# A change to a kernel

A Trainium2 kernel in Tile. Each change is traced through the code before it is run; then its result is given, and at the end why.

## The inputs

The reference program's inputs, by name, type and shape:

~~~text
L0_attn_x: float32 [8, 512, 128]
L0_attn_W_q: float32 [128, 128]
L0_attn_b_q: float32 [128]
L0_attn_W_k: float32 [128, 128]
L0_attn_b_k: float32 [128]
L0_attn_W_v: float32 [128, 128]
L0_attn_b_v: float32 [128]
L0_attn_W_o: float32 [128, 128]
L0_attn_b_o: float32 [128]
L0_attn_rel_k_table: float32 [5, 8]
L0_attn_rel_v_table: float32 [5, 8]
L0_ffn_Wqkv: float32 [6, 128, 3072]
L0_ffn_q_scale: float32 [6, 64]
L0_ffn_k_scale: float32 [6, 64]
L0_ffn_Wo: float32 [6, 1024, 128]
L0_ffn_ln_g: float32 [6, 128]
L0_ffn_ln_b: float32 [6, 128]
L0_ffn_W1: float32 [6, 128, 682]
L0_ffn_b1: float32 [6, 682]
L0_ffn_W2: float32 [6, 341, 128]
L0_ffn_b2: float32 [6, 128]
~~~

## The kernel

This version passes the check below. Parts that the changes do not touch are left out, as marked.

~~~python
import math
from contextlib import ExitStack
import numpy as np
import concourse.bass as bass
import concourse.tile as tile
from concourse import mybir
from concourse._compat import with_exitstack
from concourse.masks import make_identity
F32 = mybir.dt.float32
F32R = mybir.dt.float32r
BF16 = mybir.dt.bfloat16
I32 = mybir.dt.int32
AF = mybir.ActivationFunctionType
ALU = mybir.AluOpType
AX = mybir.AxisListType
PSUM = bass.MemoryType.PSUM
P = 128
B, S, E = 8, 512, 128
NT = S // P
NEG = -1.0e30
AH, AD = 16, 8
VW = AH * (AD + 1) + 32 - (AD + 1)
INV = 1.0 / math.sqrt(AD)
PSA = (2, 3, 2)
LEAD = 55
LAG = 3
OFF = (-34, -19, -13, -12, -9, -1, 6, 7, 3, 3, -3, 14, 27, -23)
ENG = dict(ou="A", qs="V", ks="V", mask="P", p6=7)
EARLY = (1, 2)
EARLY_N = 17
DEPTH = 6
H, D = 16, 64
INNER = H * D
W = 32
ORDERS = (
    "p0 p1 v0 f s0 w2 + p2 f p3 q0 f f q1 s1 w2 k0 v1 w1 a0 r a1 w1 k1 v2 v3",
    "p0 s0 w2 p1 p2 v0 q0 f p3 f + f q1 s1 w2 k0 v1 w1 a0 r a1 w1 k1 v2 v3 f",
    "p0 p1 s0 w2 v0 v1 f p2 q0 q1 p3 s1 w2 k0 w1 + a0 r a1 w1 k1 v2 v3",
    "p0 p1 s0 w2 v0 f p2 q0 + q1 p3 v1 s1 w2 k0 w1 a0 r a1 w1 k1 v2 v3",
)
PSB = (2, 6)
VAR = {'Z': '', 'N': '', 'C': '0', 'D': 0, 'hl': 'P', 'xl': 'P', 'fl': 'P', 'v': 'AAAA', 'q': 'AA', 'k': 'AA', 'pr': 'P', 'R5': 0, 'lo2': 'V'}
NW = P // W
QK_SCALE = 8.0
DFF = int(E * 4 * 2 / 3)
FCH = [(c, min(P, DFF - c)) for c in range(0, DFF, P)]
LN_EPS = 1e-5
LATE = ((slice(0, E // 2), 0), (slice(E // 2, E), 1))
RSQRT = float(0x5F3759DF)
def rsqrt(nc, y, x, t, s=None):
    v = nc.vector
    v.tensor_scalar(y.bitcast(I32), x.bitcast(I32), -0.5, RSQRT, ALU.mult, ALU.add)
    v.tensor_mul(t, x, y)
    v.tensor_mul(t, t, y)
    if s is None:
        v.scalar_tensor_tensor(t, t, -10 / 3, t, ALU.add, ALU.mult)
    else:
        v.tensor_scalar_add(s, t, -10 / 3)
        v.tensor_mul(t, t, s)
    v.scalar_tensor_tensor(y, t, 5.0, y, ALU.add, ALU.mult)
    v.tensor_mul(t, x, y)
    v.scalar_tensor_tensor(t, t, -0.5 * (3 / 8) ** 3, y, ALU.mult, ALU.mult)
    v.scalar_tensor_tensor(y, t, 1.5 * (3 / 8), y, ALU.add, ALU.mult)
@with_exitstack
def kernel_body(ctx: ExitStack, tc: tile.TileContext, i: dict, out: bass.AP):
    nc = tc.nc
    const = ctx.enter_context(tc.tile_pool(name="const", bufs=1))
    state = ctx.enter_context(tc.tile_pool(name="state", bufs=1))
    ident = const.tile([P, P], F32, name="ident")
    make_identity(nc, ident)
    ident_b = const.tile([P, P], BF16, name="ident_b")
    nc.vector.tensor_copy(ident_b, ident)
    xt = state.tile([P, B, S + 1], F32, name="xt")
    nc.vector.memset(xt[:, :, 0:1], 0.0)
    spare = {}
    layers = local_layers(tc, i, ident, ident_b, xt, out, spare)
    rel_attention(tc, i, ident, ident_b, xt, out, layers, spare)
    for _ in layers:
        pass
@with_exitstack
def rel_attention(ctx: ExitStack, tc, i, ident, ident_b, xt, out, layers, spare):
    nc = tc.nc
    cp = ctx.enter_context(tc.tile_pool(name="a_const", bufs=1))
    p2 = ctx.enter_context(tc.tile_pool(name="a_p2", bufs=2))
    p6 = ctx.enter_context(tc.tile_pool(name="a_p6", bufs=ENG["p6"]))
    p9 = ctx.enter_context(tc.tile_pool(name="a_p9", bufs=9))
    ps_e = ctx.enter_context(tc.tile_pool(name="a_e", bufs=PSA[1], space=PSUM))
    ps_t = ctx.enter_context(tc.tile_pool(name="a_t", bufs=PSA[2], space=PSUM))
    ps_o = ctx.enter_context(tc.tile_pool(name="a_o", bufs=1, space=PSUM))
    spare["pool"] = ps_t
    before = ExitStack()
    bp = before.enter_context(tc.tile_pool(name="a_before", bufs=2, side="right"))
    ps_s = before.enter_context(tc.tile_pool(name="a_s", bufs=PSA[0], space=PSUM, side="right"))
    work = {}
    def rows(x, b):
        return x[b].rearrange("(t p) e -> p t e", p=P)
    def fetch(b):
        x = p2.tile([P, NT, E], F32, name="a_x", bufs=1)
        nc.sync.dma_start(out=x, in_=rows(i["x"], b))
        work[b] = {"x": x, "own": [], "v": [], "kv": [], "q": [], "mx": {}, "p": {}}
    def fetch_again(b):
        x = work[b]["x"] = p2.tile([P, NT, E], F32, name="a_res", bufs=1)
        nc.sync.dma_start(out=x, in_=rows(i["x"], b))
        nc.gpsimd.tensor_add(x, x, bias["o"].unsqueeze(1).to_broadcast([P, NT, E]))
    fetch(0)
    weights = cp.tile([P, 4 * E], F32, name="a_weights")
    nc.scalar.dma_start(out=weights, in_=i["a_weights"])
    wqkv, wo = weights[:, : 3 * E], weights[:, 3 * E :]
    given = cp.tile([P, 4 * E + 6 * AD], F32, name="a_biases")
    nc.sync.dma_start(out=given, in_=i["a_biases"].partition_broadcast(P))
    bias = {n: given[:, k * E : (k + 1) * E] for k, n in enumerate("qkvo")}
    for k, n in enumerate(("k0", "k1", "k2", "v0", "v1", "v2")):
        bias[n] = bp.tile([P, E], F32, name=f"a_bias_{n}", bufs=1)
        nc.gpsimd.tensor_add(
            bias[n].rearrange("p (h d) -> p h d", d=AD),
            bias[n[0]].rearrange("p (h d) -> p h d", d=AD),
            given[:, 4 * E + k * AD : 4 * E + (k + 1) * AD]
            .unsqueeze(1)
            .to_broadcast([P, AH, AD]),
        )
    masks = p2.tile([P, 2 * (P + 1) + 1], F32, name="a_masks", tag="a_res", bufs=1)
    nc.scalar.dma_start(out=masks, in_=i["a_masks"])
    masks_b = cp.tile([P, 2 * (P + 1)], BF16, name="a_masks_b")
    nc.gpsimd.tensor_copy(masks_b, masks[:, : 2 * (P + 1)])
    mask, maskT = masks_b[:, : P + 1], masks_b[:, P + 1 :]
    first = cp.tile([P, 1], F32, name="a_first")
    nc.gpsimd.tensor_copy(first, masks[:, 2 * (P + 1) :])
    last = (B - 1) % 3
    qz, kTs = [], []
    for n in range(3):
        pool = cp if n == last else bp
        qz.append(pool.tile([P, 4, 4, S], F32R, name=f"a_qz{n}", bufs=1))
        kTs.append(pool.tile([P, 4, S], F32R, name=f"a_kT{n}", bufs=1))
    qs, ks = [], []
    for n in range(2):
        t = bp.tile([P, AH, 32], F32, name=f"a_qs{n}", bufs=1)
        nc.gpsimd.memset(t[:, :, 3 * AD :], 0.0)
        qs.append(t)
    for n in range(2):
        t = bp.tile([P, AH, 32], F32, name=f"a_ks{n}", bufs=1)
        nc.gpsimd.memset(t[:, :, 3 * AD :], 0.0)
        nc.gpsimd.memset(t[:, :, 3 * AD : 3 * AD + 2], 1.0)
        ks.append(t)
    vs = [cp.tile([P, NT, VW], F32, name=f"a_v{n}") for n in range(2)]
    xT = bp.tile([P, S + 1], F32, name="a_xT", bufs=1)
    nc.gpsimd.memset(xT[:, 0:1], 0.0)
    zero = bp.tile([P, 1], F32, name="a_zero", bufs=1)
    nc.gpsimd.memset(zero, 0.0)
    def clear(n):
        for j in range(4):
            for g in range(4):
                if n == 1:
                    nc.scalar.copy(qz[n][:, j, g], zero.to_broadcast([P, S]))
                    continue
                engine = nc.vector if n == 0 and g % 2 else nc.gpsimd
                engine.memset(qz[n][:, j, g].bitcast(F32), 0.0)
    def clear_values():
        for v in vs:
            nc.gpsimd.memset(v, 0.0)
            nc.gpsimd.memset(v[:, :, AD : AH * (AD + 1) : AD + 1], 1.0)
    def of_head(v, t):
        return v[:, t, : AH * (AD + 1)].rearrange("p (h d) -> p h d", d=AD + 1)[:, :, 0:AD]
    def heads(t):
        return t.rearrange("p (h d) -> p h d", d=AD)
    def wide(t):
        return t.unsqueeze(2).to_broadcast([P, AH, AD])
    def twice(t):
        return heads(t).unsqueeze(2).to_broadcast([P, AH, 2, AD])
    def turn(src):
        tr = ps_t.tile([P, 4, P], F32, name="a_turn_ps", tag="t")
        for g in range(4):
            nc.tensor.transpose(
                tr[:, g, :], src[:, 4 * g : 4 * g + 4, :].rearrange("p h r -> p (h r)"), ident
            )
        return tr
    def norm(b):
        x = work[b]["x"]
        bn = bp.tile([P, NT, 6], F32, name="a_bn")
        mv = bp.tile([P, NT, 2], F32, name="a_mv")
# ... lines 180 to 182 left out
        var = bp.tile([P, NT], F32, name="a_var")
        nc.vector.tensor_scalar_add(var, mv[:, :, 1], LN_EPS)
        rstd = bp.tile([P, NT], F32, name="a_rstd")
        rsqrt(nc, rstd, var, bp.tile([P, NT], F32, name="a_rt"))
# ... lines 187 to 190 left out
    def turn_x(b):
        tr = ps_t.tile([P, NT, P], F32, name="a_xn_ps", tag="t")
        for t in range(NT):
            nc.tensor.transpose(tr[:, t, :], work[b]["x"][:, t, :], ident)
        nc.scalar.copy(xT[:, 1 : S + 1], tr.rearrange("p t q -> p (t q)"))
        for r, c in LATE:
            nc.scalar.copy(xt[r, b, c : c + S], tr[r])
    def project(b, t):
        w = work[b]
        ps = ps_t.tile([P, 3, E], F32, name="a_tok_ps", tag="t")
        nc.tensor.matmul(
            ps.rearrange("p a e -> p (a e)"),
            lhsT=xT[:, 1 + t * P : 1 + (t + 1) * P],
            rhs=wqkv,
            start=True,
            stop=True,
        )
        ps1 = ps_t.tile([P, 2, E], F32, name="a_tok1_ps", tag="t")
        nc.tensor.matmul(
            ps1.rearrange("p a e -> p (a e)"),
            lhsT=xT[:, t * P : (t + 1) * P],
            rhs=wqkv[:, E:],
            start=True,
            stop=True,
        )
        q = bp.tile([P, E], F32, name="a_q", bufs=3)
        nc.vector.tensor_add(q, ps[:, 0, :], bias["q"])
        k0 = bp.tile([P, E], F32, name="a_k0")
        nc.vector.tensor_add(k0, ps[:, 1, :], bias["k0"])
        kv = bp.tile([P, 2, E], F32, name="a_kv", bufs=4)
        nc.scalar.copy(kv, ps[:, 1:3, :])
        kv1 = bp.tile([P, 2, E], F32, name="a_kv1", bufs=4)
        nc.scalar.copy(kv1, ps1)
        w["kv"].append((kv, kv1))
        qr, kr = qs[t % 2], ks[t % 2]
        hi = qr[:, :, 0 : 2 * AD].rearrange("p h (a d) -> p h a d", a=2)
        nc.scalar.copy(hi.bitcast(F32R), twice(q))
        (nc.gpsimd if ENG["qs"]=="P" else nc.vector).tensor_sub(qr[:, :, 2 * AD : 3 * AD].bitcast(F32R), heads(q), qr[:, :, 0:AD])
        hi = kr[:, :, 0 : 4 * AD].rearrange("p h (a d) -> p h a d", a=4)[:, :, 0:3:2, :]
        nc.scalar.copy(hi.bitcast(F32R), twice(k0))
        (nc.gpsimd if ENG["ks"]=="P" else nc.vector).tensor_sub(kr[:, :, AD : 2 * AD].bitcast(F32R), heads(k0), kr[:, :, 0:AD])
        w["q"].append(q)
    def own(b, t):
        w = work[b]
        q, (kv, kv1) = w["q"][t], w["kv"][t]
        k1 = bp.tile([P, E], F32, name="a_k1", bufs=1)
        k2 = bp.tile([P, E], F32, name="a_k2", bufs=1)
        nc.gpsimd.tensor_add(k1, kv1[:, 0, :], bias["k1"])
        nc.gpsimd.tensor_add(k2, kv[:, 0, :], bias["k2"])
        s = p9.tile([P, 2, AH], F32, name="a_s")
        nc.gpsimd.tensor_mul(k1, k1, q)
        nc.gpsimd.tensor_mul(k2, k2, q)
        nc.vector.tensor_reduce(s[:, 0, :], heads(k1), AX.X, ALU.add)
        nc.vector.tensor_reduce(s[:, 1, :], heads(k2), AX.X, ALU.add)
        if t == 0:
            nc.vector.tensor_scalar_add(s[:, 0, :], s[:, 0, :], first)
        w["own"].append(s)
    def turn_q(b, t):
        q = bp.tile([P, 4, P], F32, name="a_qT", bufs=1)
        nc.scalar.copy(q.bitcast(F32R), turn(qs[t % 2]))
        for j in range(4):
            r = slice(32 * j, 32 * j + 32)
            nc.sync.dma_start(
                out=qz[b % 3][r, j, :, t * P : (t + 1) * P].bitcast(F32), in_=q[r]
            )
    def turn_k(b, t):
        w = work[b]
        if t == 0:
            w["kT"] = kTs[b % 3]
        nc.scalar.copy(w["kT"][:, :, t * P : (t + 1) * P], turn(ks[t % 2]))
    def maxima(b, t, g):
        w = work[b]
        if g == 0:
            w["mx"][t] = bp.tile([P, AH], F32, name="a_mx")
        n = (t + 1) * P
        m = {1: 4, 2: 2, 3: 1, 4: 1}[t + 1]
        first_key = max(t * P - 1, 0)
        width = n - first_key
        for j in range(0, 4, m):
            sc = ps_s.tile([P, S], F32, name="a_sc_ps")
            sc = sc[:, : m * n].rearrange("p (a k) -> p a k", a=m)
            nc.tensor.matmul(
                sc[:, :, first_key:],
                lhsT=ident_b,
                rhs=mask[:, P + 1 - width :].unsqueeze(1).to_broadcast([P, m, width]),
                start=True,
                stop=False,
                skip_group_check=True,
            )
            for a in range(m):
                nc.tensor.matmul(
                    sc[:, a, :],
                    lhsT=qz[b % 3][:, j + a, g, t * P : n],
                    rhs=w["kT"][:, g, :n],
                    start=False,
                    stop=a == m - 1,
                    skip_group_check=True,
                )
            h = 4 * g + j
            nc.vector.reduce_max(w["mx"][t][:, h : h + m], sc, axis=AX.X)
            yield
    def take_off(b, t):
        w = work[b]
        s, mx = w["own"][t], w["mx"].pop(t)
        nc.vector.tensor_max(mx, mx, s[:, 0, :])
        nc.vector.tensor_max(mx, mx, s[:, 1, :])
        nm = bp.tile([P, AH], F32, name="a_nm")
        nc.vector.tensor_scalar_mul(nm, mx, -1.0)
        parts = w["parts"] = bp.tile([P, 4, 2, 4], F32, name="a_parts")
        hi, lo = (parts[:, :, n, :].rearrange("p j g -> p g j") for n in range(2))
        of = nm.rearrange("p (g j) -> p g j", j=4)
        nc.vector.tensor_copy(hi.bitcast(F32R), of)
        nc.vector.tensor_sub(lo.bitcast(F32R), of, hi)
        nc.vector.tensor_add(s, s, nm.unsqueeze(1).to_broadcast([P, 2, AH]))
        nc.scalar.activation(s, s, AF.Exp, scale=INV)
    def turn_maxima(b, t):
        tr = ps_t.tile([32, P], F32, name="a_nm_ps", tag="t")
        nc.tensor.transpose(tr, work[b]["parts"].rearrange("p j r g -> p (j r g)"), ident)
        nmT = bp.tile([32, P], F32, name="a_nmT")
        nc.scalar.copy(nmT.bitcast(F32R), tr)
        for j in range(4):
            r = 32 * j + 3 * AD
            nc.sync.dma_start(
                out=qz[b % 3][r : r + 2, j, :, t * P : (t + 1) * P].bitcast(F32),
                in_=nmT[8 * j : 8 * j + 8, :],
            )
    def value(b, t):
        w = work[b]
        kv, kv1 = w["kv"][t]
        nc.gpsimd.tensor_add(of_head(vs[b % 2], t), heads(kv[:, 1, :]), heads(bias["v0"]))
        v = p9.tile([P, E], F32, name="a_vo")
        v1 = bp.tile([P, E], F32, name="a_v1", bufs=1)
        s = w["own"][t]
        nc.gpsimd.tensor_add(v, kv1[:, 1, :], bias["v1"])
        nc.gpsimd.tensor_add(v1, kv[:, 1, :], bias["v2"])
        nc.gpsimd.tensor_mul(heads(v), heads(v), wide(s[:, 0, :]))
        nc.gpsimd.tensor_mul(heads(v1), heads(v1), wide(s[:, 1, :]))
        nc.gpsimd.tensor_add(v, v, v1)
        w["v"].append(v)
    def exponentials(b, g, c):
        w = work[b]
        n = S - c * P
        m = {4: 1, 3: 1, 2: 2, 1: 4}[NT - c]
        width = min(n, P + 1)
        prs = w["p"][g, c] = []
        for j in range(0, 4, m):
            ps = ps_e.tile([P, S], F32, name="a_st_ps")
            ps = ps[:, : m * n].rearrange("p (a k) -> p a k", a=m)
            for a in range(m):
                nc.tensor.matmul(
                    ps[:, a, :],
                    lhsT=w["kT"][:, g, c * P : (c + 1) * P],
                    rhs=qz[b % 3][:, j + a, g, c * P :],
                    start=a == 0,
                    stop=a == m - 1,
                    skip_group_check=True,
                )
            pr = p6.tile([P, S], F32, name="a_p")
            pr = pr[:, : m * n].rearrange("p (a k) -> p a k", a=m)
            nc.scalar.activation(pr, ps, AF.Exp, scale=INV)
            nc.gpsimd.affine_select(
                out=pr[:, :, :width],
                in_=pr[:, :, :width],
                pattern=[[0, m], [1, width]],
                compare_op=ALU.is_ge,
                fill=0.0,
                base=-2,
                channel_multiplier=-1,
            )
            prs += [pr[:, a, :] for a in range(m)]
            yield
    def product(b, g, c):
        w = work[b]
        if (g, c) == (0, 0):
            w["sum"] = p2.tile([P, 4, S], F32, name="a_ou", bufs=1)
        if c == 0:
            w["o"] = ps_o.tile([P, S], F32, name="a_o_ps")
        o = w["o"]
        for j, pr in enumerate(w["p"].pop((g, c))):
            h = (4 * g + j) * (AD + 1)
            nc.tensor.matmul(
                o[32 * j : 32 * j + 32, c * P :],
                lhsT=vs[b % 2][:, c, h : h + 32],
                rhs=pr,
                start=(c == 0),
                stop=(c == NT - 1),
                skip_group_check=True,
            )
        if c == NT - 1:
            (nc.scalar.copy if ENG["ou"][g % len(ENG["ou"])] == "A" else nc.vector.tensor_copy)(w["sum"][:, g, :], o)
    def join(b, t):
        w = work[b]
        s, v = w["own"][t], w["v"][t]
        tr = ps_t.tile([P, 4, P], F32, name="a_ou_ps", tag="t")
        for g in range(4):
            nc.tensor.transpose(tr[:, g, :], w["sum"][:, g, t * P : (t + 1) * P], ident)
        got = tr.rearrange("p g (h d) -> p (g h) d", d=32)
        rs = p2.tile([P, AH], F32, name="a_rs")
        nc.vector.tensor_add(rs, s[:, 0, :], s[:, 1, :])
        nc.vector.tensor_add(rs, rs, got[:, :, AD])
        nc.vector.reciprocal(rs, rs)
        nc.vector.tensor_add(heads(v), got[:, :, 0:AD], heads(v))
        nc.gpsimd.tensor_mul(heads(v), heads(v), wide(rs))
    def turn_joined(b):
        w = work[b]
        tr = ps_t.tile([P, NT, P], F32, name="a_oT_ps", tag="t")
        for t in range(NT):
            nc.tensor.transpose(tr[:, t, :], w["v"][t], ident)
        w["oT"] = p2.tile([P, NT, P], F32, name="a_oT", tag="a_x", bufs=1)
        nc.scalar.copy(w["oT"], tr)
    def give(b):
        w = work.pop(b)
        y = ps_t.tile([P, NT, E], F32, name="a_y_ps", tag="t")
        for t in range(NT):
            nc.tensor.matmul(y[:, t, :], lhsT=w["oT"][:, t, :], rhs=wo, start=True, stop=True)
        x = w["x"]
        nc.vector.tensor_add(x, x, y)
        nc.sync.dma_start(out=rows(out, b), in_=x)
    units = 44
    starts = (0, 4, 12, 28)
    due = {}
    def at(u, step, *args):
        due.setdefault(u, []).append((step, args))
    for b in range(B):
        u = units * b
        if b:
            at(u - LEAD - 40, fetch, b)
        at(u - LEAD + OFF[0], norm, b)
        at(u - LEAD + OFF[13], turn_x, b)
        for t in range(NT):
            v = u - LEAD + starts[t]
            at(v + OFF[1], project, b, t)
            at(v + OFF[2], own, b, t)
            at(v + OFF[3], turn_q, b, t)
            at(v + OFF[4], turn_k, b, t)
            v = u - LEAD + (starts + (units,))[t + 1]
            at(v + OFF[5], take_off, b, t)
            at(v + OFF[6], turn_maxima, b, t)
            at(v + OFF[7], value, b, t)
            at(u + units + OFF[8] + OFF[9] * t, join, b, t)
        at(u + units + OFF[10], fetch_again, b)
        at(u + units + OFF[11], turn_joined, b)
        at(u + units + OFF[12], give, b)
        for g in range(4):
            for c, k in enumerate((4, 8, 10, 11)):
                at(u + 11 * g + k - 1 + LAG, product, b, g, c)
    u = units * (B - 1)
    at(u, before.close)
    for n in range(EARLY_N):
        at(u + EARLY[0] + EARLY[1] * n, next, layers)
    at(-LEAD + OFF[1], clear, 0)
    at(-LEAD - 8, clear_values)
    at(-LEAD - 7, clear, 1)
    at(-LEAD + 20, clear, 2)
    def maxima_of(b):
        for t in range(NT):
            for g in range(4):
                yield from maxima(b, t, g)
    def exponentials_of(b):
        for g in range(4):
            for c in range(NT):
                yield from exponentials(b, g, c)
    maxs, exps = iter(()), iter(())
    with tc.manual_schedule(engines={nc.tensor.engine}):
        for u in range(min(due), max(due) + 1):
            b, k = divmod(u, units)
            if k == 0 and 0 <= b < B:
                exps = exponentials_of(b)
            next(exps, None)
            todo = due.get(u, [])
            for step, args in todo:
                if step is product:
                    step(*args)
            b, k = divmod(u + LEAD, units)
            if k == 0 and 0 <= b < B:
                maxs = maxima_of(b)
            next(maxs, None)
            for step, args in todo:
                if step is not product:
                    step(*args)
def local_layers(tc, i, ident, ident_b, xt, out, spare):
    with ExitStack() as ctx:
        yield from steps_of_layers(ctx, tc, i, ident, ident_b, xt, out, spare)
def steps_of_layers(ctx, tc, i, ident, ident_b, xt, out, spare):
    nc = tc.nc
    def pool(name, bufs, **kw):
        return ctx.enter_context(tc.tile_pool(name=name, bufs=bufs, reuse_waits="tile", **kw))
    first = ExitStack()
    spare["qk"] = first.enter_context(
        tc.tile_pool(name="b_qk", bufs=2, reuse_waits="tile", space=PSUM, side="right")
    )
    wp = pool("b_w", 2, side="right")
    w1p = pool("b_w1", 1, side="right")
    w3p = pool("b_w3", 3, side="right")
    pq = pool("b_pq", 2, side="right")
    last = {}
    def eng(c):
        return nc.gpsimd if c == "P" else nc.vector
    def ecopy(c):
        return nc.scalar.copy if c == "A" else nc.vector.tensor_copy
    def in_turn(step):
        ins = step.ins
        if "any" in last:
            tc.add_manual_dep(
                ins,
                last["any"].name,
                mybir.DependencyInfo(mybir.DependencyClass.NoSync, mybir.DependencyReason.DATA),
                reason="one table at a time",
            )
        last["any"] = ins
    def split(hi, lo, x, lo_engine=None):
        nc.scalar.copy(hi, x)
        (lo_engine or nc.vector).tensor_sub(lo, x, hi.bitcast(F32))
    def root_tile(n):
        x = spare["pool"].tile([P, 2, n], F32, name="root_ps", tag=spare.get("tag", "t"))
        return x[:, 0], x[:, 1]
    def product(ps, lhs, rhs):
        (ah, al), (bh, bl) = lhs, rhs
        nc.tensor.matmul(ps, lhsT=ah, rhs=bh, start=True, stop=False)
        nc.tensor.matmul(ps, lhsT=ah, rhs=bl, start=False, stop=False)
        nc.tensor.matmul(ps, lhsT=al, rhs=bh, start=False, stop=True)
    def load(l):
        w = {}
        w["1"] = [p2.tile([P, 2 * DFF], F32R, name=f"w1_{k}", bufs=1) for k in ("hi", "lo")]
        for c in range(0, 2 * DFF, DFF):
            raw = wp.tile([P, DFF], F32, name="w1", tag="raw", bufs=2)
            nc.sync.dma_start(out=raw, in_=i["W1"][l, :, c : c + DFF])
            split(*(x[:, c : c + DFF] for x in w["1"]), raw)
        if VAR["D"]:
            raw = wp.tile([P, len(FCH), E], F32, name="w2", tag="raw", bufs=2)
        else:
            raw = w["2f"] = p2.tile([P, len(FCH), E], F32, name="w2", bufs=1)
        if VAR["D"]: w["2"] = [p2.tile([P, len(FCH), E], F32R, name=f"w2_{k}", bufs=1) for k in ("hi", "lo")]
        for n, (c, m) in enumerate(FCH):
            nc.sync.dma_start(out=raw[:m, n, :], in_=i["W2"][l, c : c + m, :])
        for n, (c, m) in enumerate(FCH if VAR["D"] else ()):
            split(*(x[:m, n] for x in w["2"]), raw[:m, n])
        w["g"] = p2.tile([P, 3], F32, name="wg")
        for n, k in enumerate(("ln_g", "ln_b", "b2")):
            nc.sync.dma_start(out=w["g"][:, n : n + 1], in_=i[k][l].unsqueeze(1))
        w["b1"] = p2.tile([P, 2, len(FCH)], F32, name="wb1")
        for a in range(2):
            for n, (c, m) in enumerate(FCH):
                nc.sync.dma_start(
                    out=w["b1"][:m, a, n : n + 1],
                    in_=i["b1"][l, a * DFF + c : a * DFF + c + m].unsqueeze(1),
                )
        return w
    def load_scales(l):
        sc = w1p.tile([P, 4, D], F32, name="wsc")
        nc.sync.dma_start(
            out=sc.rearrange("p a d -> p (a d)"), in_=i["scales"][l].partition_broadcast(P)
        )
        return sc
    def load_table(t, sc):
        rot = w1p.tile([P, 4, D], F32, name=f"wrot{t}")
        nc.sync.dma_start(out=rot, in_=i["trig"][:, :, t])
        nc.gpsimd.tensor_mul(rot, rot, sc)
        return rot
    def load_projection(l, n):
        halves = []
        for c in (2 * n, 2 * n + 1):
            raw = wp.tile([P, 512], F32, name="wqk_raw", tag="raw", bufs=2)
            nc.sync.dma_start(out=raw, in_=i["Wqk"][l, c])
            hi = w1p.tile([P, 512], F32R, name=f"wqk_hi{c}")
            lo = w1p.tile([P, 512], F32R, name=f"wqk_lo{c}")
            split(hi, lo, raw)
            halves.append((hi, lo))
        return halves
    def load_values(l):
        joint[l] = []
        for m in range(2):
            wv = wp.tile([P, 2, 2, P], F32, name="wv_raw", tag="raw", bufs=2)
            nc.sync.dma_start(out=wv, in_=i["WvT"][l, m])
            wo = wp.tile([P, 2, 2, E], F32, name="wo_raw", tag="raw", bufs=2)
            nc.sync.dma_start(out=wo, in_=i["Wo"][l, m])
            if l == 0:
                yield
            hi = w3p.tile([P, 2, 4, E], F32R, name="wvo_hi")
            lo = w3p.tile([P, 2, 4, E], F32R, name="wvo_lo")
# ... lines 571 to 573 left out
            banks = [
                spare["pool"].tile([P, 2, 2, P], F32, name="wvo_ps", tag=spare.get("tag", "t"))
                for _ in range(2)
            ]
            for j in range(2):
                for g in range(2):
                    for p, ps in enumerate(banks):
                        r = slice(D * p, D * p + D)
                        nc.tensor.matmul(
                            ps[:, j, g, :],
                            lhsT=wv[r, j, g, :],
                            rhs=wo[r, j, g, :],
                            start=True,
                            stop=True,
                        )
            for p, ps in enumerate(banks):
                split(hi[:, :, 2 * p : 2 * p + 2, :], lo[:, :, 2 * p : 2 * p + 2, :], ps)
            yield
            yield
    def shifted(b):
        hi = pq.tile([P, S], F32R, name="xs_hi")
        lo = pq.tile([P, S], F32R, name="xs_lo")
        split(hi, lo, xt[:, b, 0:S], eng(VAR["xl"]))
        return hi, lo
    def halves(xs, t):
        return [x[:, t * P : (t + 1) * P] for x in xs]
    def project(n, c):
        part, a = divmod(c, 2)
        l, b, t = tiles[n]
        if c == 0:
            ready[n] = {"ss": pq.tile([P, 2, H], F32, name="ss")}
        if a == 0:
            ready[n][part] = [
                pq.tile([P, H, 2, D // 2], F32, name="q", bufs=4),
                pq.tile([P, H, 2, D // 2], F32, name="rot", bufs=3),
                pq.tile([P, 2, H, D // 2], F32, name="sq"),
# ... lines 610 to 614 left out
        )
        def wide(x):
            return x.unsqueeze(1).to_broadcast([P, H, D // 2])
        ps = spare["qk"].tile([P, H, D // 2], F32, name="qk_ps", tag=spare.get("tag", "qk"))
        product(ps.rearrange("p h d -> p (h d)"), halves(xs, t), w[a])
        nc.vector.tensor_mul(q[:, :, a], ps, wide(cos[:, a, :]))
        nc.vector.tensor_mul(v[:, :, 1 - a], ps, wide(sin[:, 1 - a, :]))
        nc.scalar.activation(sq[:, a], ps, AF.Square)
        if a == 0:
            return
        nc.gpsimd.tensor_add(q, q, v)
        if str(part) in VAR["C"]:
            nc.gpsimd.tensor_add(sq[:, 0], sq[:, 0], sq[:, 1])
            nc.vector.tensor_reduce(ss[:, part, :], sq[:, 0], AX.X, ALU.add)
        else:
            nc.vector.tensor_reduce(
                ss[:, part, :], sq.rearrange("p a h d -> p h a d"), AX.XY, ALU.add
            )
        ready[n][part] = q.rearrange("p h a d -> p h (a d)")
    def normalise(n):
        ss = ready[n]["ss"]
        x, t = root_tile(2 * H)
        r = pq.tile([P, 2, H], F32, name="rn")
        nc.vector.tensor_scalar_max(x, ss.rearrange("p m h -> p (m h)"), 1e-24)
        rsqrt(nc, r.rearrange("p m h -> p (m h)"), x, t, pq.tile([P, 2 * H], F32, name="rn_s"))
        for m in range(2):
            q = ready[n][m]
            nc.gpsimd.tensor_mul(q, q, r[:, m, :].unsqueeze(2).to_broadcast([P, H, D]))
    def turn_q(n, c):
        if c == 0:
            turned[n] = {"q": p2.tile([P, H // 2, P], F32, name="qT")}
        turn(ready[n][0], c, turned[n]["q"], "q")
    def turn_k(n, c):
        t = tiles[n][2]
        turned[n]["k"] = keys[:, :, t * P : W + (t + 1) * P]
        turn(ready[n][1], c, turned[n]["k"][:, :, W : W + P], "k")
        if c == 1:
            del ready[n]
    def turn(q, c, dst, what):
        tr = ps_x.tile([P, 4, P], F32, name="qkT_ps", tag="x")
        for m in range(4):
            hp = 4 * c + m
            nc.tensor.transpose(
                tr[:, m, :], q[:, 2 * hp : 2 * hp + 2, :].rearrange("p h d -> p (h d)"), ident
            )
        ecopy(VAR[what][c])(dst[:, 4 * c : 4 * c + 4, :], tr)
    def scores(n, g):
        t = tiles[n][2]
        if g == 0:
            probs[n] = {
                "pr": p2.tile([P, 2, 2, NW, 2 * W], F32, name="pr"),
                "mx": p2.tile([P, 2, 2, NW], F32, name="mx"),
                "sm": p2.tile([P, 2 * 2 * NW], F32, name="sm"),
            }
        pr, mx, sm = (probs[n][k] for k in ("pr", "mx", "sm"))
        qT, kT = turned[n]["q"], turned[n]["k"]
        mask = masks[:, 0 if t == 0 else 1].rearrange("p w k -> p (w k)")
        banks = [ps_sc.tile([P, NW, 2 * W], F32, name="sc_ps") for _ in range(2)]
# ... lines 673 to 711 left out
        eng(VAR["pr"]).tensor_mul(flat, flat, sm.unsqueeze(2).to_broadcast([P, 16, 2 * W]))
        pT = p2.tile([P, 2, 2, NW, 2, W], F32, name="pT")
# ... lines 714 to 717 left out
    def values(n, j):
        l, b, t = tiles[n]
        if j == 0:
            valued[n] = [vp.tile([P, 2, 2, E], F32, name="vw") for _ in range(NW)]
        ps = ps_x.tile([P, 512], F32, name="v_ps", tag="x")
        product(ps, halves(streams[l, b], t), joint[l][j])
        v = p3.tile([P, 512], F32, name="v")
# ... lines 725 to 730 left out
    def attend(n, p):
        t, pT = tiles[n][2], probs[n]
        if p == 0:
            attended[n] = ps_x.tile([P, E], F32, name="y_ps", tag="x")
# ... lines 735 to 752 left out
        ys = p2.tile([P, E], F32, name="ys")
        nc.scalar.copy(ys, y)
        attended[n] = ys
    def add(n):
        l, b, t = tiles[n]
        yT = ps_x.tile([P, P], F32, name="yT_ps", tag="x")
        nc.tensor.transpose(yT, attended.pop(n), ident)
        for r, c in LATE:
            at = xt[r, b, c + t * P : c + (t + 1) * P]
            nc.vector.tensor_add(at, at, yT[r])
    def feed_forward(l, b, w):
        if l == DEPTH - 1:
            res = wp.tile([P, NT, E], F32, name="res", tag="raw", bufs=2)
            nc.sync.dma_start(out=res, in_=token_rows(b))
        xs = p1.tile([P, S], F32, name="fx")
        hi = p1.tile([P, S], F32R, name="fx_hi")
        lo = p1.tile([P, S], F32R, name="fx_lo")
        split(hi, lo, xt[:, b, 0:S], eng(VAR["fl"]))
        yield
        mean = ps_x.tile([P, S], F32, name="mean_ps", tag="x")
# ... lines 773 to 775 left out
        sq = p1.tile([P, S], F32, name="fsq")
        nc.scalar.activation(sq, xs, AF.Square)
        yield
        var = ps_x.tile([P, NT], F32, name="var_ps", tag="x")
# ... lines 780 to 789 left out
        rstd = p1.tile([P, NT], F32, name="rstd")
        rsqrt(nc, rstd, ve, vt, p1.tile([P, NT], F32, name="rstd_s"))
        parts = [p1.tile([P, NT], F32R, name=f"rstd_{n}") for n in ("hi", "lo")]
# ... lines 793 to 795 left out
        dg = [p3.tile([P, NT, P], F32R, name="dg", tag="h", bufs=4) for _ in range(2)]
# ... lines 797 to 802 left out
        wide = ps_x.tile([P, S], F32, name="rstd_ps", tag="x")
# ... lines 804 to 813 left out
        hi = p1.tile([P, S], F32R, name="fx_hi")
        lo = p1.tile([P, S], F32R, name="fx_lo")
# ... lines 816 to 819 left out
        for n, (c, m) in enumerate(FCH):
            gate = ps_x.tile([P, S], F32, name="gate_ps", tag="x")
# ... lines 822 to 824 left out
        for n, (c, m) in enumerate(FCH):
            h = p3.tile([P, S], F32, name="h", bufs=4)
# ... lines 827 to 832 left out
        for n, (c, m) in enumerate(FCH):
            yield
            h = hidden[n]
            val = ps_x.tile([P, S], F32, name="val_ps", tag="x")
# ... lines 837 to 842 left out
            hh = p1.tile([P, S], F32R, name="hh", tag=("fx", "fsq", "fx_hi")[n])
            hl = p3.tile([P, S], F32R, name="hl", tag="h", bufs=4)
# ... lines 845 to 847 left out
        y = ps_x.tile([P, S], F32, name="f_ps", tag="x")
# ... lines 849 to 865 left out
    def token_rows(b):
        return out[b].rearrange("(t p) e -> p t e", p=P)
    def finish(b, res):
        for r, c in LATE:
            tr = ps_x.tile([P, NT, E // 2], F32, name="fin_ps", tag="x")
            for t in range(NT):
                nc.tensor.transpose(
                    tr[:, t], xt[r, b, c + t * P : c + (t + 1) * P], ident[r, r]
                )
            nc.vector.tensor_add(res[:, :, r], res[:, :, r], tr)
        nc.sync.dma_start(out=token_rows(b), in_=res)
    tiles = [(l, b, t) for l in range(DEPTH) for b in range(B) for t in range(NT)]
# ... lines 878 to 880 left out
    def have(n):
        return 0 <= n < len(tiles)
# ... lines 883 to 897 left out
    cp = pool("b_const", 1)
# ... lines 899 to 906 left out
    mask_f = p1.tile([P, 2, NW, 2 * W], F32, name="mask_f", tag="fsq")
    nc.sync.dma_start(out=mask_f, in_=i["b_mask"])
    masks = cp.tile([P, 2, NW, 2 * W], BF16, name="masks")
    nc.vector.tensor_copy(masks, mask_f)
    keys = cp.tile([P, H // 2, W + S], F32, name="kT")
    nc.vector.memset(keys[:, :, 0:W], 0.0)
    ones = cp.tile([P, P], F32R, name="ones")
    nc.vector.memset(ones.bitcast(F32), 1.0)
    mean_w = cp.tile([P, 1], F32, name="mean_w")
# ... lines 916 to 969 left out
    scale = base[None, :] ** ((pos - S // 2) / (W // 2)).astype(np.float64)[:, None]
# ... lines 971 to 988 left out
def kernel(**inputs):
# ... lines 990 to 992 left out
    def side(*names):
        return np.concatenate([given[f"L0_attn_{n}"] for n in names], -1)
# ... lines 995 to 1029 left out
    for n, a in arrays.items():
        feeds[f"in_{n}"] = a
        args[n] = nc.dram_tensor(
            f"in_{n}", a.shape, mybir.dt.from_np(a.dtype), kind="ExternalInput"
        ).ap()
    out = nc.dram_tensor("out_0", (B, S, E), F32, kind="ExternalOutput").ap()
# ... lines 1036 to 1040 left out
~~~

## The check

Each version is built for the chip and then run in the instruction-level simulator with its race detector on. The run must end, and the outputs must be finite and agree with the reference within bounds. A version can fail by a data race, a semaphore race, a deadlock, NaN or inf, wrong values, a read of memory that it has not written, or a refusal by the build. The simulator fills memory that was never written with NaN and refuses most reads of bytes that still belong to an earlier tile. Tile gives a tile its slot at its first write; tiles of one tag take their slots in the order in which the code first writes them, while other ready work may be reordered; a deadlock over slots is found when the kernel is built.

## Change 1, to the kernel above

~~~diff
--- before.py
+++ after.py
@@ -23,9 +23,10 @@
 INV = 1.0 / math.sqrt(AD)
 PSA = (2, 3, 2)
 LEAD = 55
+HELD = 14
 LAG = 3
 OFF = (-34, -19, -13, -12, -9, -1, 6, 7, 3, 3, -3, 14, 27, -23)
-ENG = dict(ou="A", qs="V", ks="V", mask="P", p6=7)
+ENG = dict(ou="A", qs="P", ks="P", mask="P", p6=7)
 EARLY = (1, 2)
 EARLY_N = 17
 DEPTH = 6
@@ -120,16 +121,16 @@
         )
     masks = p2.tile([P, 2 * (P + 1) + 1], F32, name="a_masks", tag="a_res", bufs=1)
     nc.scalar.dma_start(out=masks, in_=i["a_masks"])
-    masks_b = cp.tile([P, 2 * (P + 1)], BF16, name="a_masks_b")
-    nc.gpsimd.tensor_copy(masks_b, masks[:, : 2 * (P + 1)])
-    mask, maskT = masks_b[:, : P + 1], masks_b[:, P + 1 :]
+    mask = bp.tile([P, S], F32, name="a_mask", bufs=1)
+    nc.gpsimd.memset(mask, 0.0)
+    nc.gpsimd.tensor_copy(mask[:, S - P - 1 :], masks[:, : P + 1])
     first = cp.tile([P, 1], F32, name="a_first")
     nc.gpsimd.tensor_copy(first, masks[:, 2 * (P + 1) :])
     last = (B - 1) % 3
-    qz, kTs = [], []
+    qTs, kTs = [], []
     for n in range(3):
         pool = cp if n == last else bp
-        qz.append(pool.tile([P, 4, 4, S], F32R, name=f"a_qz{n}", bufs=1))
+        qTs.append(pool.tile([P, 4, S], F32R, name=f"a_qT{n}", bufs=1))
         kTs.append(pool.tile([P, 4, S], F32R, name=f"a_kT{n}", bufs=1))
     qs, ks = [], []
     for n in range(2):
@@ -144,16 +145,6 @@
     vs = [cp.tile([P, NT, VW], F32, name=f"a_v{n}") for n in range(2)]
     xT = bp.tile([P, S + 1], F32, name="a_xT", bufs=1)
     nc.gpsimd.memset(xT[:, 0:1], 0.0)
-    zero = bp.tile([P, 1], F32, name="a_zero", bufs=1)
-    nc.gpsimd.memset(zero, 0.0)
-    def clear(n):
-        for j in range(4):
-            for g in range(4):
-                if n == 1:
-                    nc.scalar.copy(qz[n][:, j, g], zero.to_broadcast([P, S]))
-                    continue
-                engine = nc.vector if n == 0 and g % 2 else nc.gpsimd
-                engine.memset(qz[n][:, j, g].bitcast(F32), 0.0)
     def clear_values():
         for v in vs:
             nc.gpsimd.memset(v, 0.0)
@@ -237,71 +228,67 @@
         k2 = bp.tile([P, E], F32, name="a_k2", bufs=1)
         nc.gpsimd.tensor_add(k1, kv1[:, 0, :], bias["k1"])
         nc.gpsimd.tensor_add(k2, kv[:, 0, :], bias["k2"])
-        s = p9.tile([P, 2, AH], F32, name="a_s")
+        s = p9.tile([P, 3, AH], F32, name="a_s")
         nc.gpsimd.tensor_mul(k1, k1, q)
         nc.gpsimd.tensor_mul(k2, k2, q)
-        nc.vector.tensor_reduce(s[:, 0, :], heads(k1), AX.X, ALU.add)
-        nc.vector.tensor_reduce(s[:, 1, :], heads(k2), AX.X, ALU.add)
+        nc.vector.tensor_reduce(s[:, 1, :], heads(k1), AX.X, ALU.add)
+        nc.vector.tensor_reduce(s[:, 2, :], heads(k2), AX.X, ALU.add)
         if t == 0:
-            nc.vector.tensor_scalar_add(s[:, 0, :], s[:, 0, :], first)
+            nc.vector.tensor_scalar_add(s[:, 1, :], s[:, 1, :], first)
         w["own"].append(s)
     def turn_q(b, t):
-        q = bp.tile([P, 4, P], F32, name="a_qT", bufs=1)
-        nc.scalar.copy(q.bitcast(F32R), turn(qs[t % 2]))
-        for j in range(4):
-            r = slice(32 * j, 32 * j + 32)
-            nc.sync.dma_start(
-                out=qz[b % 3][r, j, :, t * P : (t + 1) * P].bitcast(F32), in_=q[r]
-            )
+        nc.scalar.copy(qTs[b % 3][:, :, t * P : (t + 1) * P], turn(qs[t % 2]))
     def turn_k(b, t):
         w = work[b]
         if t == 0:
             w["kT"] = kTs[b % 3]
         nc.scalar.copy(w["kT"][:, :, t * P : (t + 1) * P], turn(ks[t % 2]))
-    def maxima(b, t, g):
+    def maxima(b, t):
         w = work[b]
-        if g == 0:
-            w["mx"][t] = bp.tile([P, AH], F32, name="a_mx")
+        s = w["own"][t]
         n = (t + 1) * P
         m = {1: 4, 2: 2, 3: 1, 4: 1}[t + 1]
-        first_key = max(t * P - 1, 0)
-        width = n - first_key
-        for j in range(0, 4, m):
-            sc = ps_s.tile([P, S], F32, name="a_sc_ps")
-            sc = sc[:, : m * n].rearrange("p (a k) -> p a k", a=m)
-            nc.tensor.matmul(
-                sc[:, :, first_key:],
-                lhsT=ident_b,
-                rhs=mask[:, P + 1 - width :].unsqueeze(1).to_broadcast([P, m, width]),
-                start=True,
-                stop=False,
-                skip_group_check=True,
-            )
-            for a in range(m):
-                nc.tensor.matmul(
-                    sc[:, a, :],
-                    lhsT=qz[b % 3][:, j + a, g, t * P : n],
-                    rhs=w["kT"][:, g, :n],
-                    start=False,
-                    stop=a == m - 1,
-                    skip_group_check=True,
-                )
-            h = 4 * g + j
-            nc.vector.reduce_max(w["mx"][t][:, h : h + m], sc, axis=AX.X)
-            yield
+        for g in range(0, 4, m):
+            for j in range(4):
+                r = slice(32 * j, 32 * j + 32)
+                sc = ps_s.tile([P, S], F32, name="a_sc_ps")
+                sc = sc[:, : m * n].rearrange("p (a k) -> p a k", a=m)
+                for a in range(m):
+                    nc.tensor.matmul(
+                        sc[:, a, :],
+                        lhsT=qTs[b % 3][r, g + a, t * P : n],
+                        rhs=w["kT"][r, g + a, :n],
+                        start=a == 0,
+                        stop=a == m - 1,
+                        skip_group_check=True,
+                    )
+                for a in range(m):
+                    h = 4 * (g + a) + j
+                    nc.vector.tensor_tensor_reduce(
+                        out=sc[:, a, :],
+                        in0=sc[:, a, :],
+                        in1=mask[:, S - n :],
+                        scale=1.0,
+                        scalar=-3.0e38,
+                        op0=ALU.add,
+                        op1=ALU.max,
+                        accum_out=s[:, 0, h : h + 1],
+                    )
+                yield
     def take_off(b, t):
         w = work[b]
-        s, mx = w["own"][t], w["mx"].pop(t)
-        nc.vector.tensor_max(mx, mx, s[:, 0, :])
-        nc.vector.tensor_max(mx, mx, s[:, 1, :])
+        s = w["own"][t]
         nm = bp.tile([P, AH], F32, name="a_nm")
-        nc.vector.tensor_scalar_mul(nm, mx, -1.0)
+        nc.vector.tensor_reduce(
+            nm, s.rearrange("p a h -> p h a"), AX.X, ALU.max, negate=True
+        )
         parts = w["parts"] = bp.tile([P, 4, 2, 4], F32, name="a_parts")
         hi, lo = (parts[:, :, n, :].rearrange("p j g -> p g j") for n in range(2))
         of = nm.rearrange("p (g j) -> p g j", j=4)
         nc.vector.tensor_copy(hi.bitcast(F32R), of)
         nc.vector.tensor_sub(lo.bitcast(F32R), of, hi)
-        nc.vector.tensor_add(s, s, nm.unsqueeze(1).to_broadcast([P, 2, AH]))
+        s = s[:, 1:3, :]
+        nc.gpsimd.tensor_add(s, s, nm.unsqueeze(1).to_broadcast([P, 2, AH]))
         nc.scalar.activation(s, s, AF.Exp, scale=INV)
     def turn_maxima(b, t):
         tr = ps_t.tile([32, P], F32, name="a_nm_ps", tag="t")
@@ -311,7 +298,7 @@
         for j in range(4):
             r = 32 * j + 3 * AD
             nc.sync.dma_start(
-                out=qz[b % 3][r : r + 2, j, :, t * P : (t + 1) * P].bitcast(F32),
+                out=qTs[b % 3][r : r + 2, :, t * P : (t + 1) * P].bitcast(F32),
                 in_=nmT[8 * j : 8 * j + 8, :],
             )
     def value(b, t):
@@ -323,29 +310,33 @@
         s = w["own"][t]
         nc.gpsimd.tensor_add(v, kv1[:, 1, :], bias["v1"])
         nc.gpsimd.tensor_add(v1, kv[:, 1, :], bias["v2"])
-        nc.gpsimd.tensor_mul(heads(v), heads(v), wide(s[:, 0, :]))
-        nc.gpsimd.tensor_mul(heads(v1), heads(v1), wide(s[:, 1, :]))
+        nc.gpsimd.tensor_mul(heads(v), heads(v), wide(s[:, 1, :]))
+        nc.gpsimd.tensor_mul(heads(v1), heads(v1), wide(s[:, 2, :]))
         nc.gpsimd.tensor_add(v, v, v1)
+        nc.gpsimd.tensor_add(s[:, 0, :], s[:, 1, :], s[:, 2, :])
         w["v"].append(v)
     def exponentials(b, g, c):
         w = work[b]
         n = S - c * P
         m = {4: 1, 3: 1, 2: 2, 1: 4}[NT - c]
         width = min(n, P + 1)
-        prs = w["p"][g, c] = []
-        for j in range(0, 4, m):
+        for j in range(4):
+            r = slice(32 * j, 32 * j + 32)
             ps = ps_e.tile([P, S], F32, name="a_st_ps")
             ps = ps[:, : m * n].rearrange("p (a k) -> p a k", a=m)
             for a in range(m):
                 nc.tensor.matmul(
                     ps[:, a, :],
-                    lhsT=w["kT"][:, g, c * P : (c + 1) * P],
-                    rhs=qz[b % 3][:, j + a, g, c * P :],
+                    lhsT=w["kT"][r, g + a, c * P : (c + 1) * P],
+                    rhs=qTs[b % 3][r, g + a, c * P :],
                     start=a == 0,
                     stop=a == m - 1,
                     skip_group_check=True,
                 )
-            pr = p6.tile([P, S], F32, name="a_p")
+            if m == 1:
+                pr = p6.tile([P, S], F32, name="a_p")
+            else:
+                pr = p6.tile([P, S], F32, name="a_held", bufs=HELD)
             pr = pr[:, : m * n].rearrange("p (a k) -> p a k", a=m)
             nc.scalar.activation(pr, ps, AF.Exp, scale=INV)
             nc.gpsimd.affine_select(
@@ -357,7 +348,8 @@
                 base=-2,
                 channel_multiplier=-1,
             )
-            prs += [pr[:, a, :] for a in range(m)]
+            for a in range(m):
+                w["p"].setdefault((g + a, c), []).append(pr[:, a, :])
             yield
     def product(b, g, c):
         w = work[b]
@@ -386,8 +378,7 @@
             nc.tensor.transpose(tr[:, g, :], w["sum"][:, g, t * P : (t + 1) * P], ident)
         got = tr.rearrange("p g (h d) -> p (g h) d", d=32)
         rs = p2.tile([P, AH], F32, name="a_rs")
-        nc.vector.tensor_add(rs, s[:, 0, :], s[:, 1, :])
-        nc.vector.tensor_add(rs, rs, got[:, :, AD])
+        nc.vector.tensor_add(rs, got[:, :, AD], s[:, 0, :])
         nc.vector.reciprocal(rs, rs)
         nc.vector.tensor_add(heads(v), got[:, :, 0:AD], heads(v))
         nc.gpsimd.tensor_mul(heads(v), heads(v), wide(rs))
@@ -432,23 +423,22 @@
         at(u + units + OFF[11], turn_joined, b)
         at(u + units + OFF[12], give, b)
         for g in range(4):
-            for c, k in enumerate((4, 8, 10, 11)):
-                at(u + 11 * g + k - 1 + LAG, product, b, g, c)
+            for c, k in enumerate((4, 8, 6, 7)):
+                at(u + 12 + 8 * g + k - 1 + LAG, product, b, g, c)
     u = units * (B - 1)
     at(u, before.close)
     for n in range(EARLY_N):
         at(u + EARLY[0] + EARLY[1] * n, next, layers)
-    at(-LEAD + OFF[1], clear, 0)
     at(-LEAD - 8, clear_values)
-    at(-LEAD - 7, clear, 1)
-    at(-LEAD + 20, clear, 2)
     def maxima_of(b):
         for t in range(NT):
-            for g in range(4):
-                yield from maxima(b, t, g)
+            yield from maxima(b, t)
     def exponentials_of(b):
+        yield from exponentials(b, 0, 3)
+        for g in (0, 2):
+            yield from exponentials(b, g, 2)
         for g in range(4):
-            for c in range(NT):
+            for c in range(2):
                 yield from exponentials(b, g, c)
     maxs, exps = iter(()), iter(())
     with tc.manual_schedule(engines={nc.tensor.engine}):
~~~

### Trace

**Step 1. Hunks in order.**
- Constants: `HELD = 14`; `qs` and `ks` go to `"P"`.
- Mask: `masks_b` goes; `mask` is now F32 [128,512] in `bp`. `qz` becomes `qTs`, three F32R [128,4,512] tiles.
- `zero` and `clear` go.
- `own`: `s` becomes [P,3,AH]; rows 1 and 2 hold the own scores.
- `turn_q` copies PSUM straight to `qTs`.
- `maxima`: 32-row matmuls per `j`, and a masked max through `tensor_tensor_reduce` into `s[:, 0, h]`.
- `take_off`: one negated reduction, then rows 1:3 of `s`. `turn_maxima`: new DMA destination.
- `value`: rows 1 and 2, then their sum into row 0.
- `exponentials`: 32-row matmuls, tag `a_held`, keys `(g + a, c)`.
- `join` reads row 0. Schedule: product units, order of `exponentials_of`, `clear` calls removed.

**Step 2. Moved subtractions.** With `qs="P"`, GpSimd subtracts `qr[:, :, 0:AD]` from `heads(q)`. Both lie in SBUF: `q` comes from a VectorE add of PSUM, and `qr` is written by ScalarE. No operand is in PSUM, which the Trainium skill's "PSUM — Partial Sum Buffer" page forbids to GpSimd. The cross-engine waits come from Tile. Legal.

**Step 3. Mask columns.** `memset(mask, 0.0)` covers all 512 columns, then columns 383..511 take `masks[:, :129]`. For t=0, n=128, `mask[:, 384:]` is mask columns 1..128, as the old `mask[:, P + 1 - 128 :]` gave. For t=3, n=512, the last 129 columns carry the mask, as the old `first_key` 383 did. The last `maxima` trip of batch 7 is at unit 308-55+43 = 296, before `before.close` at 308. All bytes are written and alive.

**Step 4. Query layout without zero padding.** Does removing `clear` leave unwritten rows? `turn` places head 4g+j at partitions 32j..32j+31, slot g. All 32 columns per head of `qs` are written: 0..15 by `hi`, 16..23 by the subtraction, 24..31 by the memset. `turn_q` then writes all 128 partitions of columns tP..tP+127. A matmul over `r` contracts only head j's rows, so padding is not needed. `kTs` has the same layout.

`turn_maxima` writes rows 32j+24 and 32j+25 of all four g: [2,4,128] against `nmT[8*j : 8*j + 8]`, ordered (r g). The counts and order match. It runs at starts[t+1]+6, after `maxima(b, t)` has finished with tile t's columns. Reuse of `qTs[b % 3]` starts at u-67, while batch b-3's exponentials end before u-88. Sound.

**Step 5. Row tiles and banks.** Could two row tiles write one bank at once? Each `j` allocates its own `sc` or `ps`, of 512 F32, which is one bank. With two `a_s` slots, j=2 returns to j=0's bank only after the VectorE reads of j=0, which follow its matmuls. Within one bank all `a` use the same `r`; `start=a == 0` clears the bits once and the rest overwrite disjoint columns. No collision.

**Step 6. Masked max.** `tensor_tensor_reduce` takes one PSUM input (`sc`) and one SBUF input (`mask`), and writes F32 back to PSUM. That agrees with the one-PSUM-input rule and the 4-byte write rule. At t=0, m=4, four trips over j fill h=4a+j, all 16. At t=1 there are eight trips, at t=2 and t=3 sixteen each: 44 in total, agreeing with `starts` (0,4,12,28). `own` runs 13 units before. `take_off` comes at starts[t+1]-1, after that unit's `next(maxs)`, so row 0 is complete. The Trainium skill does not say how `negate=True` is lowered; the name means the negated maximum, which the use of `nm` needs.

**Step 7. `s` afterwards.** The exponential is applied to rows 1:3. `value` reads rows 1 and 2, then writes their sum to row 0, after `take_off` has read it. `join` adds row 0 to `got[:, :, AD]`. This equals the former sum.

**Step 8. Slots of the probabilities.** Exponential units are: 0..3 for c=3 of all g, 4..11 for c=2, then 12+8g..15+8g for c=0 and 16+8g..19+8g for c=1. That is 44. `a_held` takes 12 tiles per batch. With 14 slots there is no cycle.

For `a_p`, tiles of units 12..18 fill seven slots; product (0,0) at unit 18 frees four before unit 19 needs one. At unit 22 the tiles of 16..22 are seven again, and product (0,1) comes that unit. No cycle. Lists under `(g + a, c)` receive j=0..3 in order, before `pop`.

**Step 9. Product order.** Units are u+12+8g+k-1+3 with k from `(4, 8, 6, 7)`:
- g=0: c=0 at 18, c=2 at 20, c=3 at 21, c=1 at 22.
- g=1: 26, 28, 29, 30. g=3: 42, 44, 45, 46.

So c=1 is the last product. Does `product` follow this? It is unchanged: `start=(c == 0)` is still first, but the evacuation stands under `if c == NT - 1:`, that is c=3. At unit 21 `w["sum"][:, 0, :]` is copied from `o` after c=0, 2 and 3. The c=1 matmuls are traced at unit 22, after that copy; Tile orders their write behind its read. Nothing copies `o` again: at unit 26 `w["o"]` is a new tile. The same holds at every g.

**Step 10. Effect.** The c=1 matmul would add `vs[:, 1]` times `pr` to columns 128..511. Its loss drops keys of tile 1 from both the values and the `AD` column of ones, for every query from 130 on, in all heads and batches. `join` renormalises by the remaining sum, with the positive own terms in it. The result is finite but lacks up to 128 keys per query. `give` writes it to `out`, which the last layer takes up as `res`. `sum` itself is wholly written: c=0 covers all 512 columns, so no unwritten read arises.

**Step 11. Space.** `bp` loses two 32 KiB tiles for 8 KiB ones and gains a 2 KiB mask. On the left, `qz1` gives back 24 KiB while `a_held` adds 28 KiB. The total cannot be formed from the printed lines.

**Step 12. Weighing.** The lost c=1 product is certain on every schedule, since it is fixed by the trace order and dependencies. Left-side growth of about 4 KiB, or a builder rule on the new reduction, is only possible. The forecast is finite outputs that differ from the reference.

Verdict before the run: it gives wrong values (chance of passing: 3 in 100).

### Result

The version deadlocked.

~~~text
DeadlockException: Deadlock detected!
Tile a_res_2378 (needed by I-2379, InstDMACopy from kernel.py::104) is waiting for a slot of tag 'a_res' (without tag= or offset=, a tile's tag is its name) of pool 'a_p2' (bufs=1); all of that tag's slots are held by a_res_1555.
Tile a_s_1262 (needed by I-1265, InstTensorReduce from kernel.py::234) is waiting for a slot of tag 'a_s' (without tag= or offset=, a tile's tag is its name) of pool 'a_p9' (bufs=9); all of that tag's slots are held by a_s_1182, a_s_214, a_s_236, a_s_277, a_s_461, a_s_594, a_s_645, a_s_713, a_s_952.
Tile a_vo_1797 (needed by I-1799, InstTensorTensor from kernel.py::311) is waiting for a slot of tag 'a_vo' (without tag= or offset=, a tile's tag is its name) of pool 'a_p9' (bufs=9); all of that tag's slots are held by a_vo_1008, a_vo_1244, a_vo_1537, a_vo_1651, a_vo_430, a_vo_493, a_vo_627, a_vo_804, a_vo_891.
Tile a_k2_1385 (needed by I-1387, InstTensorTensor from kernel.py::230) is waiting for a slot of tag 'a_k2' (without tag= or offset=, a tile's tag is its name) of pool 'a_before' (bufs=1); all of that tag's slots are held by a_k2_1259.
Tile a_k1_1384 (needed by I-1386, InstTensorTensor from kernel.py::229) is waiting for a slot of tag 'a_k1' (without tag= or offset=, a tile's tag is its name) of pool 'a_before' (bufs=1); all of that tag's slots are held by a_k1_1258.
Tile a_sc_ps_1513 (needed by I-1514, InstMatmult from kernel.py::257) is waiting for a slot of tag 'a_sc_ps' (without tag= or offset=, a tile's tag is its name) of pool 'a_s' (bufs=2); all of that tag's slots are held by a_sc_ps_1487, a_sc_ps_1503.
Tile a_v1_2061 (needed by I-2063, InstTensorTensor from kernel.py::312) is waiting for a slot of tag 'a_v1' (without tag= or offset=, a tile's tag is its name) of pool 'a_before' (bufs=1); all of that tag's slots are held by a_v1_1798.
If the tiles on a line above must be live at the same time, raise bufs= for their tag or give some of them another tag.
[cut]
~~~

## Trying a fix

The message shows `a_s_1262` waiting with all nine `a_s` slots held. `a_s_1262` is the tenth, batch 2, t=1; it needs a slot freed by `join(0, 0)` at unit 47. Change 1 makes `maxima` write `s[:, 0, h : h + 1]`, so its trips of units 37 and 38 cannot finish and keep both `a_sc_ps` slots. `a_sc_ps_1513`, unit 39, stops TensorE, whose fixed order puts `join` later. Formerly `a_mx` took the maxima, and `s` was not needed before `take_off`. Tile (2, 2) starts `maxima` at 45, and its third trip, at 47, still precedes that `join`. So indices 0 to 10 must fit: eleven slots, keeping the single reduction. Separately, steps 9 and 10 found the early copy in `product`: c=1 must stop and evacuate.

~~~diff
--- before.py
+++ after.py
@@ -229,5 +229,5 @@
         nc.gpsimd.tensor_add(k1, kv1[:, 0, :], bias["k1"])
         nc.gpsimd.tensor_add(k2, kv[:, 0, :], bias["k2"])
-        s = p9.tile([P, 3, AH], F32, name="a_s")
+        s = p9.tile([P, 3, AH], F32, name="a_s", bufs=11)
         nc.gpsimd.tensor_mul(k1, k1, q)
         nc.gpsimd.tensor_mul(k2, k2, q)
@@ -366,8 +366,8 @@
                 rhs=pr,
                 start=(c == 0),
-                stop=(c == NT - 1),
+                stop=(c == 1),
                 skip_group_check=True,
             )
-        if c == NT - 1:
+        if c == 1:
             (nc.scalar.copy if ENG["ou"][g % len(ENG["ou"])] == "A" else nc.vector.tensor_copy)(w["sum"][:, g, :], o)
     def join(b, t):
~~~

With eleven slots, `own(2, 3)` at unit 48 is the first to need a reused one, freed by `join(0, 0)` at 47; later batches repeat this. Copying at c=1, units 22, 30, 38 and 46, takes all four products and precedes `join` at 47. Two more slots cost 384 bytes per partition. The left side grows by about 4 KiB with `a_held`, and its total rests on lines left out: the main risk, with the lowering of the new reductions next. Chance of passing: 77 in 100.

The patched version passed the check.

The patched version passed; it was not run on a chip. This shows that eleven slots suffice and bears out the copy at `c == 1`, though no run tested either hunk alone. The feared excess of left-side space, whose total rests on lines left out, did not appear. The patch cures the fault and keeps the single reduction, giving up only two more `a_s` slots. A separate maxima tile in `maxima` and `take_off` would be another place to mend.

## Why change 1 failed

The deciding rule: when a reduction that frees a PSUM bank writes into a pooled tile, the bank waits for that tile's slot too, and a TensorE step that waits for the bank must not stand, in the fixed code order, ahead of the TensorE step that the slot's release needs. It follows from the slot rule in the check and from `manual_schedule`.

Before the change two things protected these lines. `maxima` reduced into `a_mx`, so the first TensorE step that needed `s` of tile (2, 1) was `turn_maxima(2, 1)` at unit 51. The first add of `join` read both rows of `s` without the transposes; now it takes row 0 together with `got`, so the release too stands behind TensorE.

The second fault has its own rule: an accumulated bank is copied out after the group's last matmul in traced order, which is c=1 here.

On a chip. The build stops while the instructions are being ordered, so no program exists and nothing reaches a chip.

The trace in hindsight. Step 6 went wrong. It noted that `own` runs 13 units before `maxima` and took the tile as available; no step counted the slots of `s = p9.tile([P, 3, AH], F32, name="a_s")`. Step 7 followed the same tile to `join` but checked only its values, not that the last read of `s` now waits for the transposes through `got`, and Step 8 counted `a_held` and `a_p` alone.

The printed offsets show it: `own(2, 1)` at 88-55+4-13 = 24 makes the tenth request of a tag with nine slots, the `maxima` trips that write this tile begin at unit 37, and `join(0, 0)`, which frees the first slot, stands at unit 47.

Steps 9 and 10 stand by the code. They describe a second fault, which was not run alone because the build stopped first; the patched version moves copy and `stop` to `c == 1`. Step 12 ranked it first without weighing that a deadlock at build comes before any value.

To carry over. When a reduction that frees a PSUM bank is redirected into a long-lived tile, count that tile's slots from first write to last read, and compare the release with the first fixed-order TensorE step that now depends on it.
